# A change to a kernel

A Trainium2 kernel in raw Bass. Each change is traced through the code before it is run; then its result is given, and at the end why.

## The inputs

From the reference program:

~~~python
kernel_name = 'mk_decoder_postln_d1_seqx_r8_5a9664'
~~~

The reference program's inputs, by name, type and shape:

~~~text
x: float32 [64, 64, 128]
ctx_1024: float32 [64, 64, 128]
L0_attn_mask: bool [4, 256]
L0_attn_W_qk: float32 [128, 1024]
L0_attn_W_v: float32 [128, 128]
L0_attn_W_out: float32 [128, 128]
L0_attn_b_out: float32 [128]
L0_attn_conv: float32 [8, 21]
L0_xattn_w_igate: float32 [4, 384]
L0_xattn_b_igate: float32 [4]
L0_xattn_w_fgate: float32 [4, 384]
L0_xattn_b_fgate: float32 [4]
L0_xattn_ln_weight: float32 [128]
L0_ffn_shared_up: float32 [1, 128, 512]
L0_ffn_shared_down: float32 [1, 512, 128]
L0_ffn_routed_up: float32 [8, 128, 512]
L0_ffn_routed_down: float32 [8, 512, 128]
L0_ffn_router_w: float32 [128, 8]
~~~

## The kernel

This version passes the check below. Parts that the changes do not touch are left out, as marked.

~~~python
import concourse.bass as bass
from concourse import mybir
from contextlib import ExitStack
F32 = mybir.dt.float32
F32R = mybir.dt.float32r
BF16 = mybir.dt.bfloat16
I32 = mybir.dt.int32
ALU = mybir.AluOpType
ACT = mybir.ActivationFunctionType
AX = mybir.AxisListType
P = 128
B, S, D = 64, 64, 128
NT = B * S // P
# ... lines 14 to 17 left out
DV = D // H
# ... lines 19 to 22 left out
FILL_TILES = 2 * NT + E
SLOT_TILES = FILL_TILES - 1
# ... lines 25 to 31 left out
ROW = D + 2
GATE, DEST = D, D + 1
DUMP = 9
REG = B * S + P
# ... lines 36 to 54 left out
def decoder_layer(nc, x, ctx_in, w_qk, w_v, w_out, b_out, conv, w_ig, b_ig, w_fg, b_fg, ln_w,
# ... lines 56 to 68 left out
    slots = nc.dram_tensor("slots", (E * REG + FILL_TILES * P, ROW), F32, kind="Internal").ap()
    routed = nc.dram_tensor("routed", (2 * B * S + DUMP * P, D), F32, kind="Internal").ap()
    tkr = sb("tkr", [P, NT, ROW])
    tok = tkr[:, :, 0:D]
    x2T = sb("x2T", [P, NT * P])
    total_in = sb("total_in", [P, NT, D])
    wup = sb("wup", [P, E * FF])
    wdn = sb("wdn", [P, E * FC * D])
    sup = sb("sup", [P, FF])
    sdn = sb("sdn", [P, FC, D])
# ... lines 79 to 82 left out
    bout = sb("bout", [P, D])
    wv = sb("wv", [P, D])
    wo = sb("wo", [P, D])
    wq_hi = sb("wq_hi", [P, H, D], F32R)
    wq_lo = sb("wq_lo", [P, H, D], F32R)
# ... lines 88 to 92 left out
    gw = sb("gw", [2 * NH, 3 * D])
# ... lines 94 to 98 left out
    lnw = sb("lnw", [P, D])
# ... lines 100 to 113 left out
    o = sb("o", [P, D])
    oT = sb("oT", [P, P])
    res = sb("res", [P, GT, D])
# ... lines 117 to 120 left out
    cs = sb("cs", [P, GT, D])
# ... lines 122 to 184 left out
    used = sb("used", [1, E + 1])
    more = sb("more", [1, E])
    tau0 = sb("tau0", [1, ALONE])
    tcmp = sb("tcmp", [1, ALONE, E])
    texp = sb("texp", [1, ALONE])
    texpi = sb("texpi", [1, ENTRIES], I32)
    toff = sb("toff", [1, ALONE])
    toffi = sb("toffi", [1, ENTRIES], I32)
    prefill = x2T[:, 0:DUMP * ROW].rearrange("p (b r) -> p b r", r=ROW)
    shT = [qblk[a][:, :, :, :].rearrange("p n h s -> p (n h s)").rearrange("p (c w) -> p c w", w=W) for a in range(2)]
    NX = 2 * NP
    xr = [zbuf[:, n * ROW:(n + 1) * ROW] for n in range(NX)]
    yr = [rh[0][:, :, :, :].rearrange("p a h s -> p (a h s)")[:, n * D:(n + 1) * D] for n in range(4)]
    xrT = cT[0][:, 0:2 * P].rearrange("p (a d) -> p a d", a=2)
    wst = [a[:, :, :].rearrange("p a b -> p (a b)") for a in (decay, cmat)]
    wst_hi, wst_lo = ([w[:, 4 * q:4 * q + 4, :].rearrange("p a b -> p (a b)") for q in range(2)] for w in (wq_hi, wq_lo))
    xp_hi, xp_lo = ([w[1][:, q * 2 * P:(q + 1) * 2 * P] for q in range(2)] for w in (xT_hi, xT_lo))
    x2_hi, x2_lo = ([w[:, 4 * n:4 * n + 4, :].rearrange("p a b -> p (a b)") for n in range(2)] for w in (wq_hi, wq_lo))
    sup_hi, sup_lo = xT_hi[0], xT_lo[0]
    hT = prob[:, 2:4, :]
    hTp = prob[:, :, :].rearrange("p (q b) (c a d) -> p q b c a d", q=2, c=2, a=2)
    y0, y1, fin = (a[:, :].rearrange("p (t d) -> p t d", d=D) for a in (wup, wdn, x2T))
    names = """ld_tok ld_tok1 ld_wqk ld_conv ld_hank hank_ps bias_ok qzero_ok ld_attn ld_small ld_gw ld_wup ld_wdn ld_sh st_cpad cpad_ok
    const_p const_v wq_ok read_ok gwT_ps gw_ok vsteps xT_ps xT_ok xhi_ok xlo_ok
    wqlo_ok z_ps z_ok s_ps v_ps v_ok logit_ok exp_ok pT_ps pT_ok av_ps o_ok oT_ps oT_ok pr_ps
    res_ok stat_ok mv_ok lnv_ok rstd_ok x1_ok asteps cs_ok x1T_ps x1T_ok cT_ps cT_ok g_ps
    vc_ps nrm_ok nsq_ok fabs_ok fexp_ok flog_ok igsteps al_ok rh_ok mrow_ok emx_ok floor_ok qblk_ok
    vals_ok dd_ps decay_ok c_ok u_ps h_ok hsq_ok hva_ok hn_ok hln_ok hrs_ok res1_ok mv1_ok lnv1_ok
    rstd1_ok x2_ok bsteps x2T_ps lg_ps lg_ok lmax_ok lexp_ok tokb_ok lnd_ok fl_ps hlw_ok
    tk_ok x2e_ok shift_ok rsteps hotb_ok rank_ps cum_ok slot_ok cnt_ok toff_ok st_pad iota_ok
    pre_ok mask_ok shu_ps sh_ok shd_ps shk_ps base_ok xr_ps xrT_ok up_ps wst_ok hT_ok y_ps y_ok passed_pool
    passed_dve passed_act passed_pe mv2_ok lnv2_ok rstd2_ok fina_ok find_ok tot_ps st_fin st_out""".split()
    s = {n: sem(n) for n in names}
    ld_xr = [sem(f"ld_xr{n}") for n in range(NP)]
    sc_y = [sem(f"sc_y{n}") for n in range(4)]
    ld_y = [sem(f"ld_y{n}") for n in range(NG)]
    scat = [sem(f"scat{n}") for n in range(NR)]
    def g4(t):
        return bass.ds(t, GT)
    SH_BANK = [0, 1, 7, 3]
    FIN_BANK = [4, 5, 0, 1, 2, 3, 6, 7]
    A_TILES = [(3, g + 1) for g in range(NG - 3)] + [(4, NG - 2), (0, NG - 2), (4, NG - 1)]
    D_TILES = [(1, g + 1) for g in range(NG - 3)] + [(0, NG - 3), (4, NG - 2), (0, NG - 2)]
    def total(t):
        g, k = t // GT, t % GT
        return bank[FIN_BANK[g]][:, k * D:(k + 1) * D]
    def x_bank(g):
        return bank[4 if g == 0 else 0]
    def places(r):
        return bank[5 if r < NR - 2 else 6][:, 264:264 + (RT + 1) * E]
    def c_bank(g):
        return bank[5 if g == 0 else 1]
    block = es.enter_context(nc.Block())
    @block.sync
    def _(sp):
        def load_x(g):
            r = slice(g * GT, g * GT + GT)
            if g > 1:
                sp.wait_ge(s["ld_tok"], 16 * (g - 1))
            sp.dma_start(tok[:, r, :], x_tok[:, r, :]).then_inc(s["ld_tok1" if g == 1 else "ld_tok"], 16)
        sp.dma_start(cin[:, :], conv).then_inc(s["ld_conv"], 16)
        load_x(0)
        sp.dma_start(wqk, w_qk).then_inc(s["ld_wqk"], 16)
        load_x(1)
        sp.dma_start(gw[0:NH, :], w_ig).then_inc(s["ld_gw"], 16)
        sp.dma_start(gw[NH:2 * NH, :], w_fg).then_inc(s["ld_gw"], 16)
        for dst, src in ((bi[:, :], bass.AP(tensor=b_ig.tensor, offset=0, ap=[[0, P // NH], [1, NH], [1, 1]])),
                         (bf[:, :], bass.AP(tensor=b_fg.tensor, offset=0, ap=[[0, P // NH], [1, NH], [1, 1]])),
                         (rw[:, :], router_w),
                         (lnw[:, :], bass.AP(tensor=ln_w.tensor, offset=0, ap=[[0, P], [1, D]]))):
            sp.dma_start(dst, src).then_inc(s["ld_small"], 16)
        sp.wait_ge(s["cpad_ok"], 3)
        sp.dma_start(conv_pad, cpad[:, :]).then_inc(s["st_cpad"], 16)
        sp.wait_ge(s["st_cpad"], 16)
        sp.dma_start(hankel, bass.AP(tensor=conv_pad.tensor, offset=0, ap=[[1, S], [P, H], [1, S]])).then_inc(s["ld_hank"], 16)
        for g in range(2, NG):
            load_x(g)
        sp.wait_ge(s["pre_ok"], 1)
        for n in range(FILL_TILES // DUMP):
            rows = slice(E * REG + n * DUMP * P, E * REG + (n + 1) * DUMP * P)
# ... lines 265 to 270 stand in the diff
                     ro_down.rearrange("e (c p) h -> p e c h", p=P)).then_inc(s["ld_wdn"], 16)
        def context(g):
            if g > 0:
                sp.wait_ge(s["cT_ps"], g)
            sp.dma_start(cs[:, :, :], ctx_tok[:, g * GT:g * GT + GT, :]).then_inc(s["cs_ok"], 16)
        def second_copy(g):
            r = slice(g * GT, g * GT + GT)
            sp.wait_ge(s["x2_ok"], GT * g + GT)
            if g > 0:
                sp.wait_ge(s["tk_ok"], 16 * g)
            sp.dma_start(tk1[:, r, 0:D], tok[:, r, :]).then_inc(s["tk_ok"], 16)
        for g in range(5):
            context(g)
        sp.wait_ge(s["iota_ok"], 1)
        sp.dma_start(wup[:, :].rearrange("p (e f) -> p e f", e=E), ro_up.rearrange("e h f -> h e f")).then_inc(s["ld_wup"], 16)
        for g in range(NG):
            second_copy(g)
            if g + 5 < NG:
                context(g + 5)
        def load_pair(p, m):
            row = sp.value_load(toffi[0:1, bass.ds(p, 1)], min_val=0, max_val=E * REG - 2 * P)
            both = zbuf[:, 2 * m * ROW:(2 * m + 2) * ROW].rearrange("p (a r) -> p a r", a=2)
            sp.dma_start(both, slots[bass.ds(row, 2 * P), :].rearrange("(a p) r -> p a r", p=P)).then_inc(ld_xr[m], 16)
        def pair_again(i, m):
            for n in (2 * m, 2 * m + 1):
                sp.wait_ge(sc_y[n % 4], 16 * (4 * i - 3 + n // 4))
            load_pair(i * NP + m, m)
        def pair_loop(lo, hi):
            with sp.Fori(lo, hi) as i:
                for m in range(NP):
                    pair_again(i, m)
        def load_alone(t):
            n = t % NX
            sp.wait_ge(sc_y[n % 4], 16 * ((t - NX) // 4 + 1))
            row = sp.value_load(toffi[0:1, t - MATES:t - MATES + 1], min_val=0, max_val=E * REG + (SLOT_TILES - 1) * P)
            sp.dma_start(xr[n][:, :], slots[bass.ds(row, P), :]).then_inc(ld_xr[n // 2], 16)
        sp.wait_ge(s["toff_ok"], 1)
        for b in range(NR // 2):
            sp.wait_ge(scat[b], 16 * 2 * RT)
        for m in range(NP):
            load_pair(m, m)
        sp.wait_ge(s["cnt_ok"], 1)
        for e in range(E):
            row = sp.value_load(padi[0:1, e:e + 1], min_val=0, max_val=E * REG - P)
            sp.dma_start(slots[bass.ds(row, P), :], slots[E * REG + e * P:E * REG + e * P + P, :]).then_inc(s["st_pad"], 16)
        sp.wait_ge(s["toff_ok"], 2)
        sp.wait_ge(scat[NR - 2], 16 * 2 * RT)
        pair_loop(PAIRS[0] // NP, PAIRS[1] // NP)
        sp.wait_ge(s["toff_ok"], 3)
        sp.wait_ge(scat[NR - 1], 16 * 2 * RT)
        pair_loop(PAIRS[1] // NP, MATES // NP)
        pair_again(MATES // NP, 0)
        sp.wait_ge(s["toff_ok"], 4)
        sp.wait_ge(s["st_pad"], 16 * E)
        for t in range(2 * MATES, SLOT_TILES):
            load_alone(t)
        for n in range(4):
            sp.wait_ge(sc_y[n], 16 * len(range(n, SLOT_TILES, 4)))
        for g in range(NG):
            r = slice(g * GT, g * GT + GT)
            if g >= 2:
                sp.wait_ge(ld_y[max(g - 3, 0)], 32)
            for k, y in enumerate((y0, y1)):
                sp.dma_start(y[:, r, :], routed[k * B * S:(k + 1) * B * S, :].rearrange("(p t) d -> p t d", t=NT)[:, r, :])\
                    .then_inc(ld_y[g], 16)
        for g in range(NG):
            r = slice(g * GT, g * GT + GT)
            sp.wait_ge(s["fina_ok"], A_TILES[g][1])
            sp.wait_ge(s["find_ok"], D_TILES[g][1])
            sp.dma_start(out_tok[:, r, :], fin[:, r, :]).then_inc(s["st_fin"], 16)
        sp.wait_ge(s["st_fin"], 16 * NG)
    @block.gpsimd
    def _(pool):
        st = Steps(pool, s["const_p"])
        def x_lo(g, q):
            pool.wait_ge(s["xhi_ok"], g + 1)
            if not isinstance(g, int) or g >= 2:
                pool.wait_ge(s["z_ps"], H * (g - 1))
            pool.wait_ge(s["xT_ok"], g + 1)
            pool.tensor_tensor(xT_lo[q][:, :], xTp[q][:, :], xT_hi[q][:, :], ALU.subtract).then_inc(s["xlo_ok"], 1)
        def bias_in(g):
            r = g4(g * GT) if not isinstance(g, int) else slice(g * GT, g * GT + GT)
            pool.wait_ge(s["ld_attn"], 16 * 3)
            pool.wait_ge(s["xT_ps"], g + 1)
            pool.tensor_tensor(tok[:, r, :], tok[:, r, :], bout[:, :].unsqueeze(1).broadcast_to([P, GT, D]), ALU.add)\
# ... lines 356 to 370 left out
        st(pool.tensor_tensor(cen[:, :], cen[:, :], ident[:, :], ALU.add))
# ... lines 372 to 381 left out
        st(pool.memset(prefill[:, :, :], 0.0))
        pool.iota(prefill[:, :, :].bitcast(I32)[:, :, DEST], [[P, DUMP]], base=2 * B * S,
# ... lines 384 to 398 left out
        mst(pool.tensor_scalar(drop_s[:, :, 0], drop_s[:, :, 0], -BIG, None, ALU.add))
        pool.wait_ge(s["gw_ok"], 1)
        mst(pool.tensor_scalar(emul[:, :], onlymask[:, :], -1.0, None, ALU.add))
        mst(pool.tensor_scalar(row[:, NH:2 * NH], row[:, NH:2 * NH], onlymask[:, 0:1], None, ALU.add))
        for q in range(2):
            for k in range(GT):
                r = slice(k * HR, k * HR + 2 * NH)
                mst(pool.tensor_scalar(al[q][r, k, :, :], al[q][r, k, :, :], a_add[r, 0:1], None, ALU.add))
        pool.wait_ge(s["ld_small"], 16 * 4)
        mst(pool.tensor_scalar(onlymask[:, :], onlymask[:, :], -2.0 * BIG, None, ALU.mult))
        mst(pool.tensor_tensor(bi[:, :], bi[:, :], onlymask[:, :], ALU.add))
        def weighted(g):
# ... lines 411 to 413 left out
            pool.tensor_tensor(hlw[:, :, :].rearrange("p (k h) d -> p k (h d)", k=GT),
                               hst[g % 2][:, :, :].rearrange("p (k h) d -> p k (h d)", k=GT),
                               lnw[:, :].unsqueeze(1).broadcast_to([P, GT, D]), ALU.mult).then_inc(s["hlw_ok"], 1)
# ... lines 417 to 437 left out
            scatter(5)
            pool.wait_ge(s["u_ps"], GT * 5 + 4)
            scatter(6)
        def in_seventh():
            g, first = 6, 7
            weighted(g - 1)
            pool.wait_ge(s["dd_ps"], GT * g + 2)
            scatter(first)
            pool.wait_ge(s["vc_ps"], g + 2)
            scatter(first + 1)
            pool.wait_ge(s["u_ps"], GT * g + 1)
            scatter(first + 2)
            pool.wait_ge(s["dd_ps"], GT * g + 4)
            scatter(first + 3)
            pool.wait_ge(s["lg_ps"], g - 1)
            scatter(first + 4)
            pool.wait_ge(s["u_ps"], GT * g + 4)
            scatter(first + 5)
        def in_last():
            g, first = NG - 1, 13
            pool.wait_ge(s["dd_ps"], GT * g + 1)
            scatter(first)
            weighted(g - 1)
            pool.wait_ge(s["dd_ps"], GT * g + 2)
            scatter(first + 1)
            pool.wait_ge(s["dd_ps"], GT * g + 3)
            scatter(first + 2)
            pool.wait_ge(s["u_ps"], GT * g + 1)
            scatter(first + 3)
            pool.wait_ge(s["dd_ps"], GT * g + 4)
            scatter(first + 4)
            pool.wait_ge(s["u_ps"], GT * g + 2)
            scatter(first + 5)
            pool.wait_ge(s["lg_ps"], g - 1)
            scatter(first + 6)
            pool.wait_ge(s["u_ps"], GT * g + 4)
            scatter(first + 7)
        def in_shared(g):
            first = IN_B + 2 + 4 * (g - 1)
            pool.wait_ge(s["shu_ps"], FC * g + 2)
            scatter(first)
            pool.wait_ge(s["shu_ps"], FC * g + FC)
            scatter(first + 1)
            pool.wait_ge(s["shk_ps"], 3 * (g - 1) + 2)
            scatter(first + 2)
            pool.wait_ge(s["shd_ps"], g)
            scatter(first + 3)
        pool.wait_ge(s["s_ps"], NT)
        pool.iota(tk1[:, :, :].bitcast(I32)[:, :, DEST], [[1, NT]], base=B * S, channel_multiplier=NT).then_inc(s["iota_ok"], 1)
        pool.wait_ge(s["iota_ok"], 1)
        pool.wait_ge(s["igsteps"], 4)
        pool.wait_ge(s["mask_ok"], N_MASK)
        for h in range(NH // 2, NH):
            pool.tensor_scalar(rh[0][:, :, h, :], amax[:, :].rearrange("p (a s) -> p a s", a=2),
                               row[:, NH + h:NH + h + 1], row[:, h:h + 1], ALU.mult, ALU.add).then_inc(s["rh_ok"], 1)
        for g in range(1, 5):
            weighted(g - 1)
        in_sixth()
        in_seventh()
        in_last()
        weighted(NG - 1)
        first = IN_B
        pool.wait_ge(s["shu_ps"], FC + 2)
        scatter(first)
        pool.wait_ge(s["x2T_ps"], NG - 1)
        scatter(first + 1)
        pool.wait_ge(s["shu_ps"], FC + FC)
        scatter(first + 2)
        pool.wait_ge(s["shk_ps"], 2)
        scatter(first + 3)
        pool.wait_ge(s["shd_ps"], 1)
        scatter(first + 4)
        pool.wait_ge(s["lg_ps"], NG - 1)
        scatter(first + 5)
        for g in range(2, NG):
            in_shared(g)
        pool.wait_ge(s["shk_ps"], 3 * (NG - 1) + 2)
        scatter(IN_LOOP - 2)
        pool.wait_ge(s["shd_ps"], NG)
        scatter(IN_LOOP - 1)
# ... lines 518 to 524 stand in the diff
                scatter(IN_LOOP + t // 2)
        with pool.Fori(2, SLOT_TILES // NX) as i:
            for n in range(NX):
                rows_out(NX * i + n, n)
        for n in range(SLOT_TILES % NX):
            rows_out(SLOT_TILES - SLOT_TILES % NX + n, n)
    @block.scalar
    def _(act):
        def x_hi(g, q):
            act.wait_ge(s["xT_ok"], g + 1)
            if not isinstance(g, int) or g >= 2:
                act.wait_ge(s["z_ps"], H * (g - 1))
            act.activation(xT_hi[q][:, :], xTp[q][:, :], ACT.Copy).then_inc(s["xhi_ok"], 1)
        def x_evac(g, q):
            act.wait_ge(s["xT_ps"], g + 1)
            act.activation(xTp[q][:, :], bank[7][:, :], ACT.Copy).then_inc(s["xT_ok"], 1)
        def z_evac(g, h, q):
            act.wait_ge(s["z_ps"], H * g + h + 1)
            act.activation(z[q][:, h, :], bank[4 + h % 2][:, :], ACT.Copy).then_inc(s["z_ok"], 1)
        def exps(g, k):
            act.wait_ge(s["logit_ok"], GT * g + k + 1)
            act.activation(prob[:, k, :], prob[:, k, :], ACT.Exp).then_inc(s["exp_ok"], 1)
        def pT_evac(g, k):
            act.wait_ge(s["pT_ps"], GT * g + k + 1)
            act.activation(probT[:, :], bank[6][:, :], ACT.Copy).then_inc(s["pT_ok"], 1)
        def oT_evac(g, k):
            act.wait_ge(s["oT_ps"], GT * g + k + 1)
            act.activation(oT[:, :], bank[2 + k % 2][:, 136:136 + P], ACT.Copy).then_inc(s["oT_ok"], 1)
        def rsqrt(mv_sem, need, src, ln_out, ln_sem, r_out, r_sem, count):
            act.wait_ge(mv_sem, need)
            act.activation(ln_out, src, ACT.Ln, bias=eps[:, 0:1]).then_inc(ln_sem, 1)
            act.wait_ge(ln_sem, count)
            act.activation(r_out, ln_out, ACT.Exp, scale=-0.5).then_inc(r_sem, 1)
        def v_evac(g, first):
            act.wait_ge(s["v_ps"], g + 1)
            if not first:
                act.wait_ge(s["av_ps"], GT * g)
            for half in range(2):
                r = slice(half * S, half * S + S)
                act.activation(vblk[r, :, half, 0:DV], bank[7][r, :].rearrange("p (n d) -> p n d", d=DV),
                               ACT.Copy).then_inc(s["v_ok"], 1)
        def turned_x(g):
            act.wait_ge(s["x1T_ps"], g + 1)
            act.activation(xTp[g % 2][:, :], x_bank(g)[:, :], ACT.Copy).then_inc(s["x1T_ok"], 1)
        def turned_ctx(g):
            act.wait_ge(s["cT_ps"], g + 1)
            act.activation(cT[g % 2][:, :], c_bank(g)[:, :], ACT.Copy).then_inc(s["cT_ok"], 1)
        def queries(g, h):
            r = slice(h * DH, (h + 1) * DH)
            act.activation(qblk[g % 2][r, :, h, :], x_bank(g)[r, :].rearrange("p (n s) -> p n s", s=S),
                           ACT.Copy).then_inc(s["qblk_ok"], 1)
        def values(g):
            act.wait_ge(s["vc_ps"], g + 1)
            act.activation(vals[g % 2][:, :, :, 0:DH], c_bank(g)[:, :].rearrange("p (k h d) -> p k h d", k=GT, h=NH),
                           ACT.Copy).then_inc(s["vals_ok"], 1)
        def gates(g):
            act.wait_ge(s["g_ps"], g + 1)
            act.activation(flog[:, :], bank[7][:, 0:P], ACT.Abs, bias=bf[:, 0:1]).then_inc(s["fabs_ok"], 1)
            act.activation(fpre[:, :], bank[7][:, 0:P], ACT.Identity, bias=bf[:, 0:1])
            act.wait_ge(s["fabs_ok"], g + 1)
            act.activation(flog[:, :], flog[:, :], ACT.Exp, scale=-1.0).then_inc(s["fexp_ok"], 1)
            act.wait_ge(s["fexp_ok"], g + 1)
            act.activation(flog[:, :], flog[:, :], ACT.Ln, bias=1.0).then_inc(s["flog_ok"], 1)
        def maxima(g):
            act.wait_ge(s["mrow_ok"], g + 1)
            act.wait_ge(s["mask_ok"], N_MASK)
            act.activation(emx[:, :], mrow[:, :], ACT.Exp, scale=emul[:, 0:1]).then_inc(s["emx_ok"], 1)
            for h in range(NH if g > 0 else NH // 2):
                act.activation(rh[g % 2][:, :, h, :], amax[:, :].rearrange("p (a s) -> p a s", a=2), ACT.Identity,
                               scale=row[:, NH + h:NH + h + 1], bias=row[:, h:h + 1]).then_inc(s["rh_ok"], 1)
        def group_a(g, q, more, turn=True, first=False, front=False):
            if not first:
                oT_evac(g - 1, 2)
                pT_evac(g - 1, 3)
            if front:
                turned_ctx(0)
                turned_x(0)
            if more:
                z_evac(g + 1, 0, 1 - q)
                z_evac(g + 1, 1, 1 - q)
# ... lines 605 to 643 left out
        act.dma_start(bout[:, :], bass.AP(tensor=b_out.tensor, offset=0, ap=[[0, P], [1, D]])).then_inc(s["ld_attn"], 16)
# ... lines 645 to 679 left out
        def floors(g):
            act.wait_ge(s["fl_ps"], g + 1)
            act.activation(floor[g % 2][:, :, :], bank[7][:, 2 * P:3 * P].rearrange("p (k r) -> p k r", k=GT)[:, :, 0:NH],
                           ACT.Copy).then_inc(s["floor_ok"], 1)
        def decays(g, k):
            act.wait_ge(s["dd_ps"], GT * g + k + 1)
            act.activation(decay[:, k % 2, :], bank[3 + k % 2][:, 256:512], ACT.Exp).then_inc(s["decay_ok"], 1)
        def heads_of(j):
            return bank[5 + j][:, 0:264].rearrange("p (n d) -> p n d", d=DH + 1)[:, :, 0:DH]
        def heads_keep(g):
            act.wait_ge(s["nrm_ok"], g + 1)
            if g >= 2:
                act.wait_ge(s["hlw_ok"], g - 1)
            for j in range(2):
                act.activation(hst[g % 2][:, 8 * j:8 * j + 8, :], heads_of(j), ACT.Copy).then_inc(s["h_ok"], 1)
        def squares(g):
            for j in range(2):
                act.activation(hsq[:, 8 * j:8 * j + 8, :], heads_of(j), ACT.Square).then_inc(s["hsq_ok"], 1)
            act.activation(nsq[:, :], nrm[:, :, :].rearrange("p k h -> p (k h)"), ACT.Square, scale=LN_EPS ** 0.5,
                           bias=neps[:, 0:1]).then_inc(s["nsq_ok"], 1)
        def rsqrt_h(g):
            act.wait_ge(s["hva_ok"], g + 1)
            act.activation(hln[:, :], hva[:, :], ACT.Ln).then_inc(s["hln_ok"], 1)
            act.wait_ge(s["hln_ok"], g + 1)
            act.activation(hrs[:, :], hln[:, :], ACT.Exp, scale=-0.5).then_inc(s["hrs_ok"], 1)
        def rsqrt_x(g):
            rsqrt(s["mv1_ok"], GT * g + GT, mv[:, :, 1], lnv[:, :], s["lnv1_ok"], rstd[:, :], s["rstd1_ok"], g + 1)
        def group_b(g):
            now, before, last = 0 <= g < NG, 0 <= g - 1 < NG, 0 <= g - 2 < NG
            after, second = 0 <= g + 1 < NG, 0 <= g + 2 < NG
            if now:
                floors(g)
            if before:
                heads_keep(g - 1)
            if g >= 4 and g % 2 == 0:
                probabilities((g - 4) // 2)
            if now:
                decays(g, 0)
            if before:
                squares(g - 1)
            if last:
                rsqrt_x(g - 2)
            if now:
                decays(g, 1)
            if after:
                queries(g + 1, 0)
                queries(g + 1, 1)
                gates(g + 1)
                values(g + 1)
            if before:
                rsqrt_h(g - 1)
            if now:
                decays(g, 2)
            if g == NG - 1:
                shared_gelu(0, [0, 1])
                act.preload_act_table_set("natural_log_exp_and_others")
            if after:
                queries(g + 1, 2)
                queries(g + 1, 3)
            if last:
                x2_keep(g - 2)
            if now:
                decays(g, 3)
            if after:
                maxima(g + 1)
            if second:
                turned_ctx(g + 2)
            if g == NG - 1:
                x2_high(2)
                rsqrt_x(g - 1)
            if g == NG - 1:
                probabilities((g - 3) // 2)
            if second:
                turned_x(g + 2)
        def x2_high(g):
            if g >= 2:
                act.wait_ge(s["shu_ps"], FC * (g - 1))
            act.wait_ge(s["x2e_ok"], g + 1)
            act.activation(x2_hi[g % 2], x2T[:, g * W:(g + 1) * W], ACT.Copy).then_inc(s["xhi_ok"], 1)
        def shared_gelu(g, chunks=range(FC)):
# ... lines 760 to 766 stand in the diff
        act.activation(sup_hi[:, :], sup[:, :], ACT.Copy).then_inc(s["xhi_ok"], 1)
        for g in range(1, NG):
            group_b(g)
            if g == 2:
                x2_high(0)
            if g == 3:
                x2_high(1)
        shared_gelu(0, [2, 3])
        heads_keep(NG - 1)
        squares(NG - 1)
        x2_keep(NG - 2)
        shared_gelu(1)
        act.preload_act_table_set("natural_log_exp_and_others")
        rsqrt_h(NG - 1)
        x2_high(3)
        shared_gelu(2)
        x2_high(4)
        act.preload_act_table_set("natural_log_exp_and_others")
        rsqrt_x(NG - 1)
        shared_gelu(3)
        x2_keep(NG - 1)
        x2_high(5)
        probabilities(NR - 1)
        for g in range(4, NG):
            shared_gelu(g)
            if g + 2 < NG:
                x2_high(g + 2)
        def gelu(t, n):
            act.wait_ge(s["up_ps"], t + 1)
            act.activation(hT[:, n % 2, :], bank[2 + n % 2][:, :], ACT.Gelu).then_inc(s["hT_ok"], 1)
        def w_high(p, q):
            e = act.value_load(texpi[0:1, bass.ds(p, 1)], min_val=0, max_val=E - 1)
            if not (isinstance(p, int) and p < 2):
                act.wait_ge(s["up_ps"], 2 * p - 2)
            act.activation(wst_hi[q], wup[:, bass.ds(e * FF, FF)], ACT.Copy).then_inc(s["wq_ok"], 1)
        def rows_high(p, q):
            act.wait_ge(s["xr_ps"], 2 * p + 2)
            act.activation(xp_hi[q], bank[q][:, 0:2 * P], ACT.Copy).then_inc(s["xhi_ok"], 1)
        def gelu_pair(p, q):
            for b in range(2):
                act.wait_ge(s["up_ps"], 2 * p + b + 1)
                act.activation(prob[:, 2 * q + b, :], bank[2 + b][:, :], ACT.Gelu).then_inc(s["hT_ok"], 1)
        def pair_step(p, q, more=True):
            rows_high(p, q)
            if not (isinstance(p, int) and p == 0):
                gelu_pair(p - 1, 1 - q)
                if more:
                    w_high(p + 1, 1 - q)
        act.wait_ge(s["ld_wup"], 16)
        act.wait_ge(s["toff_ok"], 3)
        w_high(0, 0)
        w_high(1, 1)
        for p in range(NP):
            pair_step(p, p % 2)
        with act.Fori(1, MATES // NP) as i:
            for m in range(NP):
                pair_step(NP * i + m, m % 2)
        pair_step(MATES - 1, (MATES - 1) % 2, more=False)
        gelu_pair(MATES - 1, (MATES - 1) % 2)
        for t in range(2 * MATES, SLOT_TILES):
            gelu(t, t % 2)
        act.preload_act_table_set("natural_log_exp_and_others")
        def last_rstd(g):
            r = slice(g * GT, g * GT + GT)
            act.wait_ge(s["mv2_ok"], GT * g + GT)
            act.activation(lnf[:, r], mvf[:, r, 1], ACT.Ln, bias=eps[:, 0:1]).then_inc(s["lnv2_ok"], 1)
            act.wait_ge(s["lnv2_ok"], g + 1)
            act.activation(rstdf[:, r], lnf[:, r], ACT.Exp, scale=-0.5).then_inc(s["rstd2_ok"], 1)
        def last_act(g):
            act.wait_ge(s["shift_ok"], min(g + 1, NG - 1))
            for t in range(g * GT, g * GT + A_TILES[g][0]):
                m = act.activation(fin[:, t, :], total(t), ACT.Identity, scale=rstdf[:, t:t + 1], bias=shift[:, t:t + 1])
            m.then_inc(s["fina_ok"], 1)
        last_rstd(0)
        for g in range(NG - 2):
            last_rstd(g + 1)
            last_act(g)
        last_rstd(NG - 1)
        last_act(NG - 1)
    @block.tensor
    def _(pe):
# ... lines 848 to 875 left out
        def proj(g, k):
            pe.wait_ge(s["oT_ok"], GT * g + k + 1)
            mm(bank[2 + k % 2][:, 264:264 + D], oT[:, :], wo[:, :], start=True, stop=True).then_inc(s["pr_ps"], 1)
# ... lines 879 to 881 left out
        def scores(g, k):
# ... lines 883 to 887 left out
            for c in range(H // 2):
                for e in range(2):
                    for a in range(2):
                        r, t = slice(e * DQ, (e + 1) * DQ), slice(k * P + a * S, k * P + a * S + S)
# ... lines 892 to 1015 left out
        for c in range(3):
            m = pe.transpose(bank[6][:, 8 * c:8 * c + 8], gw[:, c * D:(c + 1) * D], ident[0:8, 0:8])
# ... lines 1018 to 1062 left out
        def av(g, k):
# ... lines 1064 to 1072 left out
            for h in range(NH):
                for a in range(2):
                    r = slice(a * S, (a + 1) * S)
# ... lines 1076 to 1107 left out
        def sh_up_mm(g, chunks=range(FC)):
            for c in chunks:
# ... lines 1110 to 1113 left out
                u, f = bank[SH_BANK[c]][:, :], slice(c * P, (c + 1) * P)
# ... lines 1115 to 1166 left out
        def sh_down_mm(g):
# ... lines 1168 to 1170 left out
            for k in range(GT):
                for c in range(FC):
                    m = mm(bank[4 + g % 2][:, k * D:(k + 1) * D], shT[g % 2][:, c, k * P:(k + 1) * P], sdn[:, c, :],
# ... lines 1174 to 1200 left out
        def turn(t):
# ... lines 1202 to 1204 left out
            pe.transpose(bank[t % 2][:, 0:P], xr[t % NX][:, 0:D], ident[:, :]).then_inc(s["xr_ps"], 1)
# ... lines 1206 to 1214 left out
        def down(t, n):
# ... lines 1216 to 1219 left out
            for c in range(FC):
                m = mm(bank[6 + n % 2][:, 0:D], hT[:, n % 2, c * P:(c + 1) * P],
                       wdn[:, bass.ds(e * (FC * D) + c * D, D)], start=(c == 0), stop=(c == FC - 1))
            m.then_inc(s["y_ps"], 1)
        def turn_pair(p, m, i):
            pe.wait_ge(ld_xr[m], 16 * (i + 1))
            for a in range(2):
                if a == 0 and not (isinstance(p, int) and p < 2):
                    pe.wait_ge(s["xrT_ok"], 2 * p - 2)
                pe.transpose(bank[m % 2][:, a * P:(a + 1) * P], xr[2 * m + a][:, 0:D], ident[:, :]).then_inc(s["xr_ps"], 1)
        def up_pair(p, q):
            pe.wait_ge(s["wst_ok"], 2 * p + 2)
            pe.wait_ge(s["xrT_ok"], 2 * p + 2)
            for c in range(FC):
                b, k = c // 2, slice(c * P, (c + 1) * P)
# ... lines 1235 to 1242 left out
        def down_pair(p, q):
            e = expert(p)
            pe.wait_ge(s["hT_ok"], 2 * p + 2)
            for a in range(2):
                if not (isinstance(p, int) and p == 0):
                    pe.wait_ge(s["y_ok"], 2 * p + a - 1)
                for c in range(FC):
                    m = mm(bank[6 + a][:, 0:D], hTp[:, q, c // 2, c % 2, a, :],
                           wdn[:, bass.ds(e * (FC * D) + c * D, D)], start=(c == 0), stop=(c == FC - 1))
# ... lines 1252 to 1269 left out
        def sums(g):
            r = slice(g * GT, g * GT + GT)
# ... lines 1272 to 1307 left out
    def _(dve):
# ... lines 1309 to 1339 left out
        st(tsc(lnw[:, :], lnw[:, :], 1.0, None, ALU.add))
        dve.wait_ge(s["gwT_ps"], 1)
        st(dve.tensor_copy(gwT[:, :, :], bank[6][:, 0:24].rearrange("p (a b) -> p a b", a=3)))
        st(tt(gwT[:, 1, :], gwT[:, 1, :], gwT[:, 2, :], ALU.add))
# ... lines 1344 to 1348 left out
        st(dve.tensor_reduce(row[:, :], ident[:, :].rearrange("p (k r) -> p r k", k=GT)[:, 0:2 * NH, :], AX.X, ALU.add))
        st(dve.tensor_reduce(a_add[:, :], row[:, NH:2 * NH], AX.X, ALU.add))
        st(tsc(a_add[:, :], a_add[:, :], -1.0, None, ALU.mult))
        st(dve.tensor_reduce(onlymask[:, :], ident[:, :].rearrange("p (i r) -> p i r", i=GT)[:, :, HR // 2:HR], AX.XY, ALU.add))
# ... lines 1353 to 1361 left out
        def scores(g, k, st):
            dve.wait_ge(s["s_ps"], GT * g + k + 1)
            p3 = prob[:, k, :].rearrange("p (h j) -> p h j", h=H)
            tt(prob[:, k, :].rearrange("p (e x) -> p e x", e=2), pair[:, :, 0:256],
               bias[:, :, :].rearrange("p (e c) j -> p e (c j)", e=2), ALU.add).then_inc(s["read_ok"], 1)
# ... lines 1367 to 1375 left out
        def residual(g, k):
# ... lines 1377 to 1379 left out
            tt(res[:, k, :], bank[2 + k % 2][:, 264:264 + D], tok[:, g * GT + k, :], ALU.add).then_inc(s["res_ok"], 1)
# ... lines 1381 to 1391 left out
        def front_rows(g):
# ... lines 1393 to 1397 left out
            ist(dve.tensor_tensor_scan(cumf[:, :], keep_s[:, :, :].rearrange("p a s -> p (a s)"), logf[:, :], 0.0,
                                       ALU.mult, ALU.add))
            ist(stt(arow[:, :], bank[7][:, P:2 * P], bi[:, 0:1], cumf[:, :], ALU.add, ALU.subtract))
        def front_max(g):
            if g > 0:
                dve.wait_ge(s["rh_ok"], NH * g)
            ist(dve.tensor_tensor_scan(amax[:, :], drop_s[:, :, :].rearrange("p a s -> p (a s)"), arow[:, :], 0.0,
                                       ALU.add, ALU.max))
            tt(mrow[:, :], cumf[:, :], amax[:, :], ALU.add).then_inc(s["mrow_ok"], 1)
            assert ist.n == I_STEPS
        def front_keys(g):
            for k in range(GT):
                r = slice(k * HR, k * HR + NH)
# ... lines 1411 to 1470 left out
        def variance(g):
            dve.wait_ge(s["hsq_ok"], 2 * g + 2)
            bst(dve.tensor_reduce(hva[:, :], hsq[:, :, :], AX.X, ALU.add))
            dve.wait_ge(s["nsq_ok"], g + 1)
            stt(hva[:, :], hva[:, :], 1.0 / DH, nsq[:, :], ALU.mult, ALU.add).then_inc(s["hva_ok"], 1)
        def residual_b(g):
# ... lines 1477 to 1481 left out
            tt(res[:, :, :], h3, tok[:, g4(g * GT), :], ALU.add).then_inc(s["res1_ok"], 1)
# ... lines 1483 to 1499 left out
        def route_choice(b):
# ... lines 1501 to 1507 left out
            r(dve.tensor_reduce(psum_e[:, :], lg[:, :, :], AX.X, ALU.add))
        def route_second(b):
            r(stt(lg[:, :, :], hot[:, 0, :, :], -2.0, lg[:, :, :], ALU.mult, ALU.add))
# ... lines 1511 to 1514 left out
        def route_hot(b):
            r(tt(hot[:, 1, :, :], cand[:, :, :], spread(m8[:, :], full), ALU.is_equal))
            tt(hotb[:, :, :], hot[:, 0, :, :], hot[:, 1, :, :], ALU.add).then_inc(s["hotb_ok"], 1)
        def route_gates(b):
            c = slice(b * RT, b * RT + RT)
# ... lines 1520 to 1528 left out
        def tiles_of(rows, edge):
            r(tt(cnt[:, :], rows, io_reg[:, :], ALU.subtract))
            n = edge.shape[-1]
            r(tt(gt[:, :, 0:n], spread(cnt[:, :], [1, E, n]), edge[:, :].unsqueeze(1).broadcast_to([1, E, n]), ALU.is_gt))
            r(dve.tensor_reduce(ntile[:, :], gt[:, :, 0:n], AX.X, ALU.add))
        def table(lo, n, tau, unit):
            tiles, to = [1, n, E], slice(lo, lo + n)
            r(tt(tcmp[:, 0:n, :], ctile[:, :].unsqueeze(1).broadcast_to(tiles), spread(io_tau[:, 0:n], tiles), ALU.is_le))
            r(dve.tensor_reduce(texp[:, 0:n], tcmp[:, 0:n, :], AX.X, ALU.add))
# ... lines 1538 to 1540 left out
            r(dve.tensor_reduce(toff[:, 0:n], tcmp[:, 0:n, :], AX.X, ALU.add))
            r(stt(toff[:, 0:n], tau[:, 0:n], float(unit), toff[:, 0:n], ALU.mult, ALU.add))
            dve.tensor_copy(toffi[:, to], toff[:, 0:n]).then_inc(s["toff_ok"], 1)
        def spend(n, first=False):
# ... lines 1545 to 1547 left out
            else:
                r(tt(gt[:, :, 0], capf[:, 1:E + 1], capf[:, 0:E], ALU.subtract))
                r(tt(used[:, 0:E], used[:, 0:E], gt[:, :, 0], ALU.add))
        def first_table():
            dve.wait_ge(s["cum_ok"], NR // 2)
            tiles_of(cum[:, NR // 2, :], io_full)
            r(dve.tensor_tensor_scan(ctile[:, :], one8[:, :], ntile[:, :], 0.0, ALU.mult, ALU.add))
            r(tsc(skip[:, :], ntile[:, :], -2.0 * P, float(REG), ALU.mult, ALU.add))
# ... lines 1556 to 1559 left out
        def next_table(n, rows, edge, lo, count, unit):
            tiles_of(rows, edge)
            r(tt(more[:, :], used[:, 1:E + 1], used[:, 0:E], ALU.subtract))
            r(tsc(tau0[:, :], io_tau[:, :], used[:, 0:1], None, ALU.add))
            r(tt(ntile[:, :], ntile[:, :], used[:, 0:E], ALU.subtract))
            r(dve.tensor_tensor_scan(ctile[:, :], one8[:, :], ntile[:, :], 0.0, ALU.mult, ALU.add))
            r(tt(ntile[:, :], more[:, :], ntile[:, :], ALU.subtract))
            r(tsc(skip[:, :], ntile[:, :], float(unit), float(REG), ALU.mult, ALU.add))
# ... lines 1568 to 1581 left out
        def base(g):
            dve.wait_ge(s["shd_ps"], g + 1)
            r = slice(g * GT, g * GT + GT)
            stt(total_in[:, r, :], tok[:, r, :], 2.0, bank[4 + g % 2][:, :].rearrange("p (k d) -> p k d", k=GT),
                ALU.mult, ALU.add).then_inc(s["base_ok"], 1)
# ... lines 1587 to 1692 left out
        def y_out(t, n, times):
            dve.wait_ge(s["y_ps"], t + 1)
            if not (isinstance(t, int) and t < 4):
                dve.wait_ge(sc_y[n % 4], 16 * times)
            tsc(yr[n % 4][:, :], bank[6 + n % 2][:, 0:D], xr[n % NX][:, GATE:GATE + 1], None,
# ... lines 1698 to 1752 left out
        def shifts(g):
            r = slice(g * GT, g * GT + GT)
# ... lines 1755 to 1793 left out
~~~

## The check

Each version is built for the chip and then run in the instruction-level simulator with its race detector on. The run must end, and the outputs must be finite and agree with the reference within bounds. A version can fail by a data race, a semaphore race, a deadlock, NaN or inf, wrong values, a read of memory that it has not written, or a refusal by the build. The simulator fills memory that was never written with NaN and refuses most reads of bytes that still belong to an earlier tile.

## Change 1, to the kernel above

~~~diff
--- before.py
+++ after.py
@@ -265,6 +265,11 @@
             if n > 0:
                 sp.wait_ge(s["pr_ps"], 2 * n)
             sp.dma_start(slots[rows, :].rearrange("(b p) r -> p b r", p=P), prefill[:, :, :]).then_inc(s["st_out"], 16)
+        for n in range(9):
+            nb = 9 if n < 8 else 1
+            rows = slice(n * 9 * P, (n * 9 + nb) * P)
+            sp.wait_ge(s["st_out"], 16 * (FILL_TILES // DUMP + n))
+            sp.dma_start(routed[rows, :].rearrange("(b p) r -> p b r", p=P), prefill[:, 0:nb, 0:D]).then_inc(s["st_out"], 16)
         sp.dma_start(sup[:, :], sh_up[0]).then_inc(s["ld_sh"], 16)
         sp.dma_start(sdn[:, :, :], sh_down[0].rearrange("(c p) h -> p c h", p=P)).then_inc(s["ld_sh"], 16)
         sp.dma_start(wdn[:, :].rearrange("p (e c h) -> p e c h", e=E, c=FC),
@@ -518,7 +523,7 @@
         def rows_out(t, n):
             pause(pool, s["y_ok"], t + 1, s["passed_pool"])
             pool.indirect_dma_start(routed, bass.IndirectOffsetOnAxis(ap=xr[n][:, :].bitcast(I32)[:, DEST:DEST + 1], axis=0),
-                                    yr[n % 4][:, :], None).then_inc(sc_y[n % 4], 16)
+                                    yr[n % 4][:, :], None, compute_op=ALU.add).then_inc(sc_y[n % 4], 16)
         for t in range(2 * NX):
             rows_out(t, t % NX)
             if t % 2 == 0 and IN_LOOP + t // 2 < 2 * NT:
@@ -760,7 +765,7 @@
             for c in chunks:
                 act.wait_ge(s["shu_ps"], FC * g + c + 1)
                 act.activation(shT[g % 2][:, c, :], bank[SH_BANK[c]][:, :], ACT.Gelu).then_inc(s["sh_ok"], 1)
-        act.wait_ge(s["st_out"], 16 * (FILL_TILES // DUMP))
+        act.wait_ge(s["st_out"], 16 * (FILL_TILES // DUMP + 9))
         turned_x(1)
         group_b(0)
         act.wait_ge(s["ld_sh"], 32)
~~~

### Trace

1. Hunk by hunk.
 - Sync queue: nine DMAs store zeros from `prefill[:, 0:nb, 0:D]` into `routed`, each behind a wait on `st_out`, each adding 16 to `st_out`.
 - Pool queue: `rows_out` gains `compute_op=ALU.add`, so the indirect scatter of `yr` into `routed` reads, adds and writes.
 - Scalar queue: the wait on `st_out` before `turned_x(1)` rises by 9 × 16.

2. Shapes. B*S = 4096 and NT = 32. `FILL_TILES // DUMP` with FILL_TILES = 64 + E: the line defining E is left out. Names such as `one8` point to E = 8, giving 72 tiles and 8 fills. `routed` has 8192 + 9·128 = 9344 rows, or 73 tiles. Trip 0 covers rows 0 to 1152, trip 4 rows 4608 to 5760, trip 7 rows 8064 to 9216, trip 8 with `nb` = 1 rows 9216 to 9344. The union is 73 tiles, without gap or overlap. Source [128, nb, 128] matches destination `(b p) r -> p b r`, which is p, nb, 128.

3. Are the source bytes zeros? `pool.memset(prefill[:, :, :], 0.0)` clears all 9·130 columns, and the iota writes only column `DEST` = 129. Columns 0 to 127 stay 0.0. The sync queue waited for `pre_ok` before the first fill; the line that raises it is not printed, but the fills already consume both results. `x2T` holds 4096 fp32 columns, so 1170 fit.

4. Can `st_out` be met by mixed increments? After the fills, trip n = 0 waits for 128, reached only when all eight fills have landed in full. It then adds 16; trip 1 waits for 144; trip 8 waits for 256 and raises the total to 272. The Trainium skill's DMA page warns that two DMAs sharing a semaphore can let an early wait pass on partial counts; here each new DMA is issued only after the previous one's full count, so 144 to 272 are each unambiguous. Any wait for 128 in left-out code keeps its meaning as well, since no new increment precedes 128.

5. Can `prefill` be overwritten while a zero store still reads it? It aliases `x2T`. The scalar queue holds at `16 * (FILL_TILES // DUMP + 9)` = 272, the new final count. The second-phase work, `group_b(0)` onward, follows on that queue, and `x2T` values derive from it. Some bodies that write `x2T` are left out; the printed barrier was moved to include all nine readers.

6. Does the longer sync queue form a cycle? The fills need `pr_ps` up to 14, given by `proj` early in the first phase. The zero stores need only the completions of the fills and their own. `ld_sh`, `ld_wdn` and `context(0)` come later, but nothing the zero stores wait for depends on them. The scalar wait for 272 then ends. No cycle.

7. Do the zeros land before the first accumulation? `rows_out(0, 0)` waits for `y_ok` 1. That follows `y_ps`, which follows `hT_ok`, raised by `gelu_pair` on the scalar queue after its wait for 272. The wait covers every zero store, so no accumulation meets NaN or an in-flight zero.

8. Is the scatter legal? Per-element accumulation belongs to GpSimd DMAs, and the skill lists an indirect scatter with accumulate-add as an existing form. Both sides are fp32, 128 elements per row, and no PSUM is involved.

9. Are destinations repeated? The skill says a repeated index within one DMA loses addends. Real rows have base 0 or `base=B * S`, one per token and choice. Padding comes from one filler tile per expert, whose dump rows run from 8192 with `[[P, DUMP]]`; the iota's remaining arguments are left out, yet nine blocks of 128 fill exactly rows 8192 to 9343. Dump rows may recur across DMAs, where a lost addend would matter only to rows that the final loads omit: they stop at 2·4096. Whether concurrent DMAs share a dump row was equally a write-write question, and nine blocks against four `sc_y` slots is the spacing; the table of empty tiles is not printed.

10. Value: each real row receives 0 + y once. The sync queue waits for all four `sc_y` totals before loading `y0` and `y1`, so the sums are unchanged.

11. The riskiest access is the accumulate's read of `routed`, closed by the scalar wait for 272 upstream of `hT_ok`. Nothing printed fails; the remaining doubt is the dump-row spacing and the unseen `x2T` writers. The forecast is a pass.

Verdict before the run: it passes the check (chance of passing: 83 in 100).

### Result

The version passed the check.

## Why change 1 passed

A near version produced NaN or inf:

~~~text
NonfiniteError: routed has 65536 nan elements, 100%
~~~

From that version to this one:

~~~diff
--- before.py
+++ after.py
@@ -266,4 +266,9 @@
                 sp.wait_ge(s["pr_ps"], 2 * n)
             sp.dma_start(slots[rows, :].rearrange("(b p) r -> p b r", p=P), prefill[:, :, :]).then_inc(s["st_out"], 16)
+        for n in range(9):
+            nb = 9 if n < 8 else 1
+            rows = slice(n * 9 * P, (n * 9 + nb) * P)
+            sp.wait_ge(s["st_out"], 16 * (FILL_TILES // DUMP + n))
+            sp.dma_start(routed[rows, :].rearrange("(b p) r -> p b r", p=P), prefill[:, 0:nb, 0:D]).then_inc(s["st_out"], 16)
         sp.dma_start(sup[:, :], sh_up[0]).then_inc(s["ld_sh"], 16)
         sp.dma_start(sdn[:, :, :], sh_down[0].rearrange("(c p) h -> p c h", p=P)).then_inc(s["ld_sh"], 16)
@@ -761,5 +766,5 @@
                 act.wait_ge(s["shu_ps"], FC * g + c + 1)
                 act.activation(shT[g % 2][:, c, :], bank[SH_BANK[c]][:, :], ACT.Gelu).then_inc(s["sh_ok"], 1)
-        act.wait_ge(s["st_out"], 16 * (FILL_TILES // DUMP))
+        act.wait_ge(s["st_out"], 16 * (FILL_TILES // DUMP + 9))
         turned_x(1)
         group_b(0)
~~~

The place most easily broken is the read that `compute_op=ALU.add` gives to `rows_out`: the scatter now reads `routed`, an Internal DRAM tensor, before adding to it. In the kernel before the change the scatter only wrote, so nobody had to fill `routed` first. The deciding rule is in the check: memory never written holds NaN, and NaN plus a row is NaN.

The near version had the accumulating scatter without the nine stores and with the old wait `16 * (FILL_TILES // DUMP)`. Its message, `routed has 65536 nan elements, 100%`, counts 65536 = 512 × 128 elements, all of them NaN. Which access was being checked is not printed, but one scatter touches only 128 × 128 = 16384 elements, while one final load into `y0` or `y1` reads 128 × GT × 128 = 65536 with GT = 4, as the eight entries of `FIN_BANK` and NT = 32 imply. So it was likely the first of those loads, whose rows the scatters had left as NaN plus a row.

Here the nine stores put zeros from `prefill[:, 0:nb, 0:D]` over all 73 tiles of rows. The raised scalar wait, `16 * (FILL_TILES // DUMP + 9)`, comes before any `gelu_pair` on that queue, hence before `hT_ok`, `y_ps`, `y_ok` and the first scatter. The same wait holds back the scalar queue's second phase while `prefill`, which lies in `x2T`, is still being read. The stores alone, without the raised wait, were not run.

The trace in hindsight. The forecast was right. Steps 3 and 7 decided it: the source columns are zero, and the scalar wait stands upstream of the first accumulation. The numbers recount: eight fills give 128, nine stores bring 272, and 8 × 1152 + 128 = 9344 rows.

Step 2 took E = 8 from names, its line being left out; step 5 left the `x2T` writers unseen; step 9 guessed at the spacing of dump rows. The pass settles these three for the check only. On the chip, two accumulating scatters in flight on one dump row could lose an addend, which would reach only rows that `y0` and `y1` never load.

To carry over. When a DMA that only wrote a buffer is turned into an accumulating one, check that every row it can address is filled first, and that a wait upstream of the first accumulation covers the last fill.
